# A change to a kernel

A Trainium2 kernel in Tile for eight cores. Each change is traced through the code before it is run; then its result is given, and at the end why.

## The inputs

From the reference program:

~~~python
kernel_name = 'mk_macaron_d1_jaxref_r8_f5131b'
~~~

The reference program's inputs, by name, type and shape, before any split over the cores:

~~~text
L0_attn_hidden_states: bfloat16 [4, 512, 256]
L0_attn_w_qkv: bfloat16 [768, 256]
L0_attn_w_o: bfloat16 [256, 256]
L0_ffn_Wg: bfloat16 [256, 8]
L0_ffn_w1: bfloat16 [8, 256, 1024]
L0_ffn_w2: bfloat16 [8, 1024, 256]
~~~

## The kernel

This version passes the check below. Parts that the changes do not touch are left out, as marked.

~~~python
import ml_dtypes
import numpy as np
import concourse.bass as bass
import concourse.tile as tile
from concourse import mybir
from concourse.libnrt import (
    CoreAddress,
    get_dma_mask_from_physical,
    logical_to_physical_core_id,
)
F32 = mybir.dt.float32
BF = mybir.dt.bfloat16
ALU = mybir.AluOpType
AF = mybir.ActivationFunctionType
AX = mybir.AxisListType
E = 8
NS = 88
TS = 7 * NS
PIECES = [(q, min(128, TS - q)) for q in range(0, TS, 128)] + [(TS, NS)]
CAP = 640.0
NEG = -30000.0
def input_shard_spec():
    return {"L0_attn_hidden_states": (("core_a", "core_b"), None, None)}
def _tables():
# ... lines 25 to 41 left out
    for c in range(8):
        b, h = c // 2, c % 2
        own = [4 * b + h, 4 * b + 3 - h]
        glob = [4 * (r // 2) + (r % 2 if t == 0 else 3 - r % 2) for r in range(8) for t in range(2)]
        for t in range(2):
            core[c, :, t * 16 : (t + 1) * 16] = [
                float(g < own[t] and not (t == 1 and g == own[0])) for g in glob
            ]
        core[c, :, 32] = h
        core[c, :, 33] = 1 - h
        core[c, :, 34] = 0.0 if h else NEG
        core[c, :, 35] = NEG if h else 0.0
        core[c, :, 36] = -((p % 32) == 16).astype(np.float32)
        core[c, :, 37] = p
        core[c, :, 38] = p + 128
        core[c, :, 39] = 1e-5
    return bf.astype(ml_dtypes.bfloat16), core
def _route(arm, rank):
    dst = logical_to_physical_core_id(arm.logical - arm.logical % 8 + rank, arm.node_id_4)
    a = CoreAddress.from_physical(dst)
    return dict(pid=a.pnc, routing_id=a.rid, dma_engine_mask=get_dma_mask_from_physical(arm.pa.phys, dst))
def kernel(tc: tile.TileContext, ins: dict, outs: list) -> None:
    nc = tc.nc
# ... lines 65 to 67 left out
    wg_d = ins["L0_ffn_Wg"]
    w1_d = ins["L0_ffn_w1"]
    w2_d = ins["L0_ffn_w2"]
    out = outs[0]
    tb_np, core_np = _tables()
    tb_d = nc.inline_tensor(tb_np, name="tb")
    core_d = nc.inline_tensor(core_np, name="coretab")
    V, S, P, G = nc.vector, nc.scalar, nc.tensor, nc.gpsimd
    from contextlib import ExitStack
    with ExitStack() as st:
        const = st.enter_context(tc.sbuf_pool(name="const", bufs=1))
        wk = st.enter_context(tc.sbuf_pool(name="wk", bufs=2))
        ps = st.enter_context(tc.psum_pool(name="ps", bufs=1))
        turns = {}
        def bank(ring, shape, dt):
            k = turns[ring] = turns.get(ring, -1) + 1
            return ps.tile(shape, dt, tag=f"A{ring[k % len(ring)]}", bufs=1, name="pA")
        def pA(shape, dt=F32):
            return bank((0, 1, 2, 3, 4, 5), shape, dt)
        pA6 = pA
        def pM(shape, dt=F32):
            return bank((0, 1, 2), shape, dt)
        def pX(shape, dt=F32):
            return bank((3, 4, 5), shape, dt)
        def pC(shape, dt=F32):
            return ps.tile(shape, dt, tag="C", bufs=2, name="pC")
        fin = const.tile([128, 8, 2, 256], BF, name="fin")
        cntR = [const.tile([1, 8, 16], F32, name=f"cntR{i}") for i in range(2)]
        recvT = const.tile([128, 2, 256], BF, name="recvT")
        wB = [const.tile([128, 2048], BF, name=f"wB{e}") for e in range(E)]
        cc = st.enter_context(
            tc.collective(
                replica_groups=[list(range(8))],
                shared_outs=[fin[:], cntR[0][:], cntR[1][:], recvT[:]] + [w[:] for w in wB[2:]],
                sems=19,
            )
        )
        S.preload_act_table_set("natural_log_exp_and_others")
        pid = nc.sync.partition_id()
        h = pid % 2
        xt = const.tile([128, 2, 256], BF, name="xt")
        nc.sync.dma_start(xt[:, 0, :], x_d[0, bass.ds(h * 128, 128), :])
        nc.sync.dma_start(xt[:, 1, :], x_d[0, bass.ds(384 - h * 128, 128), :])
        tb = const.tile([128, tb_np.shape[1]], BF, name="tb")
        nc.scalar.dma_start(tb[:], tb_d[:, :])
        wg = const.tile([128, 2, E], BF, name="wg")
        nc.scalar.dma_start(wg[:], wg_d[:, :].rearrange("(c p) e -> p c e", p=128))
        ct = const.tile([128, 44], F32, name="ct")
        wA = [const.tile([128, 2048], BF, name=f"wA{e}") for e in range(E)]
        w1 = [[w[e][:, 0:1024].rearrange("p (c f) -> p c f", c=2) for w in (wA, wB)] for e in range(E)]
        w2 = [[w[e][:, 1024:2048].rearrange("p (k d) -> p k d", k=4) for w in (wA, wB)] for e in range(E)]
        wqkv = const.tile([128, 6, 256], BF, name="wqkv")
        wo = const.tile([128, 2, 256], BF, name="wo")
        loads = []
        def load(eng, e, own, hh):
            half = hh if own == 0 else 1 - hh
            loads.append(eng.dma_start(w1[e][own], w1_d[e, :, bass.ds(half * 512, 512)].rearrange("(c p) f -> p c f", p=128)))
            loads.append(eng.dma_start(w2[e][own], w2_d[e, bass.ds(half * 512, 512), :].rearrange("(k p) d -> p k d", p=128)))
        load(nc.sync, 0, 0, h)
        load(nc.sync, 0, 1, h)
        load(nc.sync, 1, 0, h)
        nc.sync.dma_start(ct[:], core_d[bass.ds(pid, 1), :, :].rearrange("o p f -> (o p) f"))
        load(nc.sync, 2, 0, h)
        load(nc.sync, 1, 1, h)
        for e in range(3, E):
            load(nc.sync, e, 0, h)
        for k in range(12, len(loads)):
            tc.add_manual_dep(
                loads[k].ins,
                loads[k - 3].ins.name,
                mybir.DependencyInfo(mybir.DependencyClass.Sync, mybir.DependencyReason.DATA),
                reason="leave the queues free for the sends",
            )
        def load_attention(after):
            for d in (
                nc.sync.dma_start(wqkv[:], wqkv_d[:, :].rearrange("(a p) f -> p a f", p=128)),
                nc.sync.dma_start(wo[:], wo_d[:, :].rearrange("(a p) f -> p a f", p=128)),
            ):
                tc.add_manual_dep(
                    d.ins,
                    after.ins.name,
                    mybir.DependencyInfo(mybir.DependencyClass.Sync, mybir.DependencyReason.DATA),
                    reason="behind the expert weights",
                )
        def send_weights(es):
            for arm in tc.SwitchCoreId([mybir.EngineType.Pool], n=128):
                rt = _route(arm, (arm.logical % 8) ^ 1)
                parts = [(e, k, slice(k * 1024, (k + 1) * 1024)) for e in es for k in range(2)]
                for e, k, R in parts:
                    cc.remote_dma(wB[e][:, R], wA[e][:, R], remote_sem=cc.sems[(5 if k == 0 else 11) + e], **rt)
                for e, k, R in parts:
                    cc.wait_inc(cc.sems[(5 if k == 0 else 11) + e], bin(rt["dma_engine_mask"]).count("1"), acquire=[wB[e][:, R]])
        ident = tb[:, 0:128]
        A0 = tb[:, 128:256]
        tri = tb[:, 256:384]
        iota = [tb[:, 384 + t * NS : 384 + (t + 1) * NS] for t in range(2)]
        iota4 = const.tile([128, 2, NS, 4], BF, name="iota4")
        for t in range(2):
            S.copy(iota4[:, t, :, :], iota[t].unsqueeze(2).to_broadcast([128, NS, 4]))
        o = 384 + 2 * NS
        nones = tb[:, o : o + 128]
        ones = tb[:, o + 128 : o + 256]
        eps = const.tile([128, 1], F32, name="eps")
        own_ = const.tile([128, 2, 1], F32, name="own")
        with tc.manual_schedule(engines={mybir.EngineType.DVE}):
            V.memset(eps[:], 1e-5)
            vown = 1 - nc.vector.partition_id() % 2
            V.memset(own_[:, bass.ds(vown, 1), :], 1.0)
        limit = const.tile([1, 1], F32, name="limit")
        V.memset(limit[:], 256.0 - NS)
        onesf = const.tile([1, 128], F32, name="onesf")
        V.memset(onesf[:], 1.0)
        ncs = const.tile([128, E], F32, name="ncs")
# ... lines 181 to 184 left out
        wgc = const.tile([128, 2, E], BF, name="wgc")
        V.scalar_tensor_tensor(wgc[:], ncs[:].unsqueeze(1).to_broadcast([128, 2, E]), 1.0 / 256, wg[:], ALU.mult, ALU.add)
        wogc = const.tile([128, 2, E], BF, name="wogc")
        lgx = const.tile([128, 2, E], F32, name="lgx")
        std1 = const.tile([128, 2], F32, name="std1")
        wqp = const.tile([128, 2, 4, 128], BF, name="wqp")
        wkp = const.tile([128, 2, 4, 128], BF, name="wkp")
        wvT = const.tile([128, 2, 256], BF, name="wvT")
        woT = const.tile([128, 2, 256], BF, name="woT")
        va = const.tile([128, 4, 16, 17], BF, name="va")
        Mp = const.tile([128, 4, 4, 4, 32], BF, name="Mp")
        rep = [const.tile([128, 2, 8], F32, name=f"rep{i}") for i in range(2)]
# ... lines 197 to 202 left out
        def order(first, then):
            tc.add_manual_dep(
                then.ins,
                first.ins.name,
                mybir.DependencyInfo(mybir.DependencyClass.NoSync, mybir.DependencyReason.DATA),
                reason="program order",
            )
        def warm(n, first=None):
            if n:
                pw = pA([128, 512])
                for _ in range(n):
                    m = P.matmul(pw[:], lhsT=wqp[:, 0, 0, :], rhs=wqp[:, 0, :, :], start=True, stop=True)
                    if first is not None:
                        order(first, m)
        def stats():
            mv = wk.tile([128, 2, 2], F32, name="mv")
            rs = wk.tile([128, 2], F32, name="rs")
            def one(t, src):
                stt = wk.tile([128, 6], F32, name="stt")
                V.bn_stats(stt[:], src)
                V.bn_aggr(mv[:, t, :], stt[:])
                S.activation(rs[:, t : t + 1], mv[:, t, 1:2], AF.Ln, bias=eps)
                S.activation(rs[:, t : t + 1], rs[:, t : t + 1], AF.Exp, scale=-0.5)
            return mv, rs, one
        def normalise(t, src, dst, mv, rs):
            return V.tensor_scalar(dst[:, t, :], src[:, t, :], mv[:, t, 0:1], rs[:, t : t + 1], ALU.subtract, ALU.mult)
        def transpose_tile(t, src, dst, copy):
            pt = pA([128, 2, 128], BF)
            for c in range(2):
                P.transpose(pt[:, c, :], src[:, t, c * 128 : (c + 1) * 128], ident)
            copy(dst[:, :, t * 128 : (t + 1) * 128], pt[:])
        def moe_start():
            xT = wk.tile([128, 2, 256], BF, name="xT")
            plg = pC([128, 2, E])
            lg = wk.tile([128, 2, E], F32, name="lg")
            mv, rs, one = stats()
            plast = [None]
            def tile_(t, xb, src):
                transpose_tile(t, xb, xT, S.copy)
                for c in range(2):
                    plast[0] = P.matmul(plg[:, t, :], lhsT=xT[:, c, t * 128 : (t + 1) * 128], rhs=wg[:, c, :], start=c == 0, stop=c == 1)
                one(t, src)
                V.scalar_tensor_tensor(lg[:, t, :], ncs[:], mv[:, t, 0:1], plg[:, t, :], ALU.mult, ALU.add)
            return lg, mv, rs, tile_, plast
        def select(i, lg):
            mx = wk.tile([128, 2, 8], F32, name="mx")
            lgr = wk.tile([128, 2, E], F32, name="lgr")
            un = wk.tile([128, 2, E], BF, name="un")
            def top2():
                V.tensor_copy(rep[i][:, :, 0:2], mx[:, :, 0:2])
                for t in range(2):
                    V.match_replace(lgr[:, t, :], rep[i][:, t, :], lg[:, t, :], -3.0e38)
                return V.tensor_scalar(un[:], lgr[:], -2.9e38, None, ALU.is_gt)
            return mx, un, top2
        def rank(i, start, hot, fill):
            lg, mv, rs, xn, mx, un = start
            pcum = pA([128, 2, E])
            P.matmul(pcum[:, 0, :], lhsT=A0, rhs=un[:, 0, :], start=True, stop=True)
            P.matmul(pcum[:, 1, :], lhsT=A0, rhs=un[:, 1, :], start=True, stop=False)
            P.matmul(pcum[:, 1, :], lhsT=nones, rhs=un[:, 0, :], start=False, stop=True)
            pcnt = pC([1, 3, E])
            P.matmul(pcnt[:, 0:2, :], lhsT=nones[:, 0:1], rhs=un[:], start=True, stop=True)
            for t in range(2):
                counted = P.matmul(pcnt[:, 2, :], lhsT=nones[:, 0:1], rhs=un[:, t, :], start=t == 0, stop=t == 1)
            hot(counted)
            fill[0]()
            rk = wk.tile([128, 2, E], BF, name="rk")
            V.tensor_copy(rk[:], pcum[:])
            cnt = const.tile([1, 16], F32, name=f"cnt{i}")
            S.activation(cnt[:], pcnt[:, 0:2, :].rearrange("p t e -> p (t e)"), AF.Copy, bias=128.0)
            over = const.tile([1, E + 1], F32, name=f"over{i}")
            S.activation(over[:, 0:E], pcnt[:, 2, :], AF.Relu, bias=limit[:], accum_out=over[:, E : E + 1])
            Gh = wk.tile([128, 2, 2, NS, 4], BF, name="Gh", bufs=1)
            for q in range(2):
                for t in range(2):
                    onehot = V.tensor_tensor(
                        Gh[:, t, q, :, :],
                        iota4[:, t, :, :],
                        rk[:, t, q * 4 : q * 4 + 4].unsqueeze(1).to_broadcast([128, NS, 4]),
                        ALU.is_equal,
                    )
                if q == 0:
                    fill[1]()
            return lg, mx, rs, xn, rk, Gh, cnt, over, onehot
        def moe(i, finish, hooks, ranked, resid=None):
            lg, mx, rs, xn, rk, Gh, cnt, over, onehot = ranked
            flag = nc.values_load(over[:, E : E + 1].bitcast(mybir.dt.int32))
            inc = cc.remote_dma_broadcast_einops(cntR[i][:], cnt[:], remote_sem=cc.sems[i], repeat="R p f -> S p R f")
            cc.wait_inc(cc.sems[i], inc, acquire=[cntR[i][:]])
            W = V if i == 0 else G
            if "sends" in hooks:
                hooks["sends"]()
            xg = wk.tile([128, 2, E, NS], BF, name="xg", bufs=1)
            for q in range(2):
                for c in range(2):
                    pg = pA([128, NS, 4])
                    for t in range(2):
                        P.matmul(pg[:], lhsT=xn[:, t, c * 128 : (c + 1) * 128], rhs=Gh[:, t, q, :, :], start=t == 0, stop=t == 1)
                    if c == 0:
                        S.copy(xg[:, c, q * 4 : q * 4 + 4, :], pg[:].rearrange("p s e -> p e s"))
                    else:
                        V.tensor_copy(xg[:, c, q * 4 : q * 4 + 4, :], pg[:].rearrange("p s e -> p e s"))
            ex = wk.tile([128, 2, E], F32, name="ex")
            sm = wk.tile([128, 2], F32, name="sm")
            W.tensor_tensor(ex[:], lg[:], mx[:, :, 0:1].to_broadcast([128, 2, E]), ALU.subtract)
            for t in range(2):
                S.activation(ex[:, t, :], ex[:, t, :], AF.Exp, scale=rs[:, t : t + 1], accum_out=sm[:, t : t + 1])
            gate = wk.tile([128, 2, E], F32, name="gate")
            lpos = wk.tile([128, 2, E], F32, name="lpos")
            gpos = wk.tile([128, 2, E], F32, name="gpos")
            pr = wk.tile([1, 2, E, 16], F32, name="pr")
            def gates():
                order(onehot, V.reciprocal(sm[:], sm[:]))
                W.tensor_tensor(gate[:], ex[:], sm[:].unsqueeze(2).to_broadcast([128, 2, E]), ALU.mult)
                W.tensor_scalar(gate[:], gate[:], 0.5, None, ALU.mult)
                W.tensor_tensor(lpos[:], rk[:], ct[:, 37:39].unsqueeze(2).to_broadcast([128, 2, E]), ALU.add)
                for t in range(2):
                    W.tensor_tensor(
                        pr[:, t, :, :],
                        cntR[i][:].rearrange("o r (t e) -> o e (r t)", e=E),
                        ct[0:1, t * 16 : (t + 1) * 16].unsqueeze(1).to_broadcast([1, E, 16]),
                        ALU.mult,
                    )
            NP = len(PIECES)
            ysb = [wk.tile([128, 256], BF, name=f"ysb{p}", bufs=1) for p in range(NP)]
            GT = wk.tile([128, 2, NP, 128], BF, name="GT", bufs=1)
            yT = wk.tile([128, 2, TS], BF, name="yT", bufs=1)
            hTs = {}
            last = [None]
            def up(e, hf):
                if hf == 0:
                    hTs[e] = wk.tile([128, 8, NS], BF, name="hT", bufs=3)
                ph = pA([128, 4, NS])
                for f in range(4):
                    for c in range(2):
                        P.matmul(ph[:, f, :], lhsT=w1[e][hf][:, c, f * 128 : f * 128 + 128], rhs=xg[:, c, e, :], start=c == 0, stop=c == 1)
                if hf == 0:
                    S.activation(hTs[e][:, 0:4, :], ph[:], AF.Relu)
                else:
                    V.tensor_scalar(hTs[e][:, 4:8, :], ph[:], 0.0, None, ALU.max)
            def down(e):
                py = pA([128, 2, NS])
                for c in range(2):
                    for f in range(8):
                        P.matmul(py[:, c, :], lhsT=w2[e][f // 4][:, f % 4, c * 128 : (c + 1) * 128], rhs=hTs[e][:, f, :], start=f == 0, stop=f == 7)
                last[0] = S.copy(yT[:, :, e * NS : (e + 1) * NS], py[:])
            def turn(p):
                q, n = PIECES[p]
                py = pA([128, 2, 128], BF)
                for c in range(2):
                    P.transpose(py[0:n, c, :], yT[:, c, q : q + n], ident)
                V.tensor_copy(ysb[p][0:n, :], py[0:n, :, :].rearrange("s c d -> s (c d)"))
            def down_last(e):
                py = pA([NS, 256])
                for f in range(8):
                    P.matmul(py[:], lhsT=hTs[e][:, f, :], rhs=w2[e][f // 4][:, f % 4, :], start=f == 0, stop=f == 7)
                S.copy(ysb[NP - 1][0:NS, :], py[:])
            acc = [None, None]
            Gw = wk.tile([128, 2, E, NS], BF, name="Gw", bufs=1)
            def weights():
                off = wk.tile([1, 16], F32, name="off")
                V.tensor_reduce(off[:], pr[:].rearrange("o t e k -> o (t e) k"), AX.X, ALU.add)
                poff = pA([128, 2, E])
                P.matmul(poff[:].rearrange("p t e -> p (t e)"), lhsT=onesf[:], rhs=off[:], start=True, stop=True)
                V.tensor_tensor(gpos[:], poff[:], lpos[:], ALU.add)
                V.scalar_tensor_tensor(gate[:], gpos[:], CAP, gate[:], ALU.is_lt, ALU.mult)
            def gweights(t, q):
                Q = slice(q * 4, q * 4 + 4)
                if i == 0:
                    for e in range(q * 4, q * 4 + 4):
                        S.activation(Gw[:, t, e, :], Gh[:, t, q, :, e - q * 4], AF.Copy, scale=gate[:, t, e : e + 1])
                    return
                W.tensor_tensor(Gw[:, t, Q, :], Gh[:, t, q, :, :].rearrange("p s e -> p e s"), gate[:, t, Q].unsqueeze(2).to_broadcast([128, 4, NS]), ALU.mult)
            def gtrans(t, ps_):
                pgt = pA([128, len(ps_), 128], BF)
                G2 = Gw[:, t, :, :].rearrange("p e s -> p (e s)")
                n = 128 if ps_[-1] < NP - 1 else NS
                for j, p in enumerate(ps_):
                    q = PIECES[p][0]
                    P.transpose(pgt[0:n, j, :], G2[:, q : q + n], ident)
                S.copy(GT[0:n, t, ps_[0] : ps_[-1] + 1, :], pgt[0:n, :, :])
            def combine(p):
                n = PIECES[p][1]
                for t in range(2):
                    if acc[t] is None:
                        acc[t] = pC([128, 256])
                        if resid is not None:
                            P.matmul(acc[t][:], lhsT=ident, rhs=resid[:, t, :], start=True, stop=False)
                    P.matmul(acc[t][:], lhsT=GT[0:n, t, p, :], rhs=ysb[p][0:n, :], start=p == 0 and resid is None, stop=p == NP - 1)
            def overflow():
                with tc.If(flag > 0):
                    xnT = wk.tile([128, 2, 256], BF, name="xnT", bufs=1)
                    for t in range(2):
                        transpose_tile(t, xn, xnT, S.copy)
                    mk = wk.tile([128, 2, E], F32, name="mk", bufs=1)
                    V.tensor_scalar(mk[:], lpos[:], NS - 0.5, None, ALU.is_gt)
                    V.tensor_tensor(mk[:], mk[:], gate[:], ALU.mult)
                    ov = wk.tile([1, E], F32, name="ov", bufs=1)
                    V.scalar_tensor_tensor(ov[:], iota[0][0:1, 0:E], 1.0 / 1024, over[:, 0:E], ALU.mult, ALU.add)
                    om = wk.tile([1, 8], F32, name="om", bufs=1)
                    oi = wk.tile([1, 8], mybir.dt.uint32, name="oi", bufs=1)
                    V.max(om[:], ov[:])
                    V.max_index(oi[:], om[:], ov[:])
                    og = wk.tile([1, E], F32, name="og", bufs=1)
                    oc = wk.tile([1, 1], F32, name="oc", bufs=1)
                    on = wk.tile([1, 1], mybir.dt.int32, name="on", bufs=1)
                    V.tensor_scalar(og[:], over[:, 0:E], 0.5, None, ALU.is_gt)
                    V.tensor_reduce(oc[:], og[:], AX.X, ALU.add)
                    V.tensor_copy(on[:], oc[:])
                    count = nc.values_load(on[:], min_val=0, max_val=E)
                    with tc.For_i(0, count, 1) as k:
                        e = nc.values_load(
                            oi[:, bass.ds(k, 1)].bitcast(mybir.dt.int32),
                            engines=[mybir.EngineType.SP, mybir.EngineType.DVE],
                            min_val=0,
                            max_val=E - 1,
                        )
                        u1 = wk.tile([128, 2, 1024], BF, name="u1", bufs=1)
                        u2 = wk.tile([128, 8, 256], BF, name="u2", bufs=1)
                        nc.sync.dma_start(u1[:], w1_d[bass.ds(e, 1), :, :].rearrange("o (c p) f -> p (o c) f", p=128))
                        nc.sync.dma_start(u2[:], w2_d[bass.ds(e, 1), :, :].rearrange("o (k p) d -> p (o k) d", p=128))
                        me = wk.tile([128, 2], F32, name="me", bufs=1)
                        V.tensor_copy(me[:].unsqueeze(2), mk[:, :, bass.ds(e, 1)])
                        hO = wk.tile([128, 8, 256], BF, name="hO", bufs=1)
                        for q in range(4):
                            ph = pA([128, 2, 256])
                            for f in range(2):
                                for c in range(2):
                                    P.matmul(ph[:, f, :], lhsT=u1[:, c, (q * 2 + f) * 128 : (q * 2 + f + 1) * 128], rhs=xnT[:, c, :], start=c == 0, stop=c == 1)
                            S.activation(hO[:, q * 2 : q * 2 + 2, :], ph[:], AF.Relu)
                        for t in range(2):
                            py = pA([128, 256])
                            for f in range(8):
                                P.matmul(py[:], lhsT=hO[:, f, t * 128 : (t + 1) * 128], rhs=u2[:, f, :], start=f == 0, stop=f == 7)
                            yO = wk.tile([128, 256], BF, name="yO", bufs=1)
                            S.activation(yO[:], py[:], AF.Copy, scale=me[:, t : t + 1])
                            P.matmul(acc[t][:], lhsT=ident, rhs=yO[:], start=False, stop=True, skip_group_check=True)
            late = i == 0
            GW, TA, TB, C0 = (2, 3, 5, 5) if late else (0, 2, 3, 4)
            todo = []
            done = 0
            up(0, 0)
            up(0, 1)
            for e in range(E):
                if e + 1 < E:
                    up(e + 1, 0)
                    if not late:
                        up(e + 1, 1)
                if e == 0:
                    gates()
                if e >= C0:
                    for p in todo:
                        combine(p)
                    todo = []
                while done < NP - 1 and PIECES[done][0] + PIECES[done][1] <= e * NS:
                    turn(done)
                    todo.append(done)
                    done += 1
                if e + 1 < E:
                    down(e)
                else:
                    down_last(e)
                if late and e + 1 < E:
                    up(e + 1, 1)
                if e == GW:
                    weights()
                    gweights(0, 0)
                    if not late:
                        gweights(1, 0)
                        gweights(0, 1)
                        gweights(1, 1)
                elif late and GW < e < GW + 4:
                    gweights(*[None, (1, 0), (0, 1), (1, 1)][e - GW])
                if e == TA:
                    gtrans(0, [0, 1])
                    gtrans(1, [0, 1])
                if e == TB:
                    gtrans(0, [2, 3, 4])
                    gtrans(1, [2, 3, 4])
                    gtrans(0, [5])
                    gtrans(1, [5])
                if e in hooks:
                    hooks[e](last[0])
            for p in todo:
                combine(p)
            combine(NP - 1)
            overflow()
            for t in range(2):
                finish(t, acc[t])
        def attn_weights(js, pA=pA):
            for j in js:
                dst = (wqp, wkp, wvT, woT)[j]
                pt = pA([128, 2, 256], BF)
                for c in range(2):
                    for a in range(2):
                        src = wo[:, a, :] if j == 3 else wqkv[:, j * 2 + a, :]
                        P.transpose(pt[:, c, a * 128 : (a + 1) * 128], src[:, c * 128 : (c + 1) * 128], ident)
                if j < 2:
                    dv = dst[:].rearrange("p c g (r j) -> p (c g r) j", j=32)[:, :, 0:16]
                    sv = pt[:].rearrange("p c (n j) -> p (c n) j", j=16)
                    if j == 0:
                        S.mul(dv, sv, 0.25)
                    else:
                        S.copy(dv, sv)
                else:
                    S.copy(dst[:], pt[:])
        x1 = const.tile([128, 2, 256], F32, name="x1")
        mv1, rs1, one1 = stats()
        def fin1(t, acc):
            one1(t, acc[:])
            S.copy(x1[:, t, :], acc[:])
        with tc.manual_schedule(engines={mybir.EngineType.Pool}):
            start = moe_start()
            lg0, mv0, rs0, tile0, plast0 = start
            for t in range(2):
                tile0(t, xt, xt[:, t, :])
            mx0, un0, top2 = select(0, lg0)
            for t in range(2):
                V.max(mx0[:, t, :], lg0[:, t, :])
            sel = top2()
            xn0 = wk.tile([128, 2, 256], BF, name="xn")
            for t in range(2):
                order(sel, normalise(t, xt, xn0, mv0, rs0))
            warm(3, plast0[0])
            ranked0 = rank(0, (lg0, mv0, rs0, xn0, mx0, un0), lambda m: warm(2, m), (lambda: None,) * 2)
            moe(0, fin1, {"sends": lambda: send_weights(range(2, E)), 5: load_attention}, ranked0, xt)
        xn1 = const.tile([128, 2, 256], BF, name="xn1")
        xn1T = const.tile([128, 2, 256], BF, name="xn1T")
        lo, hi = (0, 1), (2, 3)
        def bias(rs_, pool=None):
            pb = {}
            for r in rs_:
                pb[r] = (pool or pA)([128, 4, 128])
                P.matmul(pb[r][:], lhsT=ident, rhs=tri.unsqueeze(1).to_broadcast([128, 4, 128]), start=True, stop=False, skip_group_check=True)
            return pb
        attn_weights((0, 1))
        pb0 = bias(lo, pC)
        warm(4)
        for t in range(2):
            normalise(t, x1, xn1, mv1, rs1)
            transpose_tile(t, xn1, xn1T, S.copy if t == 0 else V.tensor_copy)
        attn_weights((2, 3))
        for arm in tc.SwitchCoreId([mybir.EngineType.Pool], n=128):
            rt = _route(arm, (arm.logical % 8) ^ 1)
            cc.remote_dma(recvT[:], xn1T[:], remote_sem=cc.sems[2], **rt)
            cc.wait_inc(cc.sems[2], bin(rt["dma_engine_mask"]).count("1"), acquire=[recvT[:]])
        qT = const.tile([128, 4, 256], BF, name="qT")
        kT = const.tile([128, 4, 4, 128], BF, name="kT")
        negone = ct[:, 36:37]
        def kproj(half, gg, pA=pA):
            srcT = xn1T if half == 0 else recvT
            pk = pA([128, 2, 256])
            for g2 in range(2):
                for c in range(2):
                    P.matmul(pk[:, g2, :], lhsT=wkp[:, c, gg * 2 + g2, :], rhs=srcT[:, c, :], start=c == 0, stop=c == 1)
            dk = kT[:, gg * 2 : gg * 2 + 2, half * 2 : half * 2 + 2, :].rearrange("p g t k -> p g (t k)")
            if half == 0:
                V.tensor_scalar(dk, pk[:], negone, None, ALU.add)
            else:
                S.activation(dk, pk[:], AF.Identity, bias=negone)
        def vproj(half, pA=pA):
            srcT = xn1T if half == 0 else recvT
            pv = pA([128, 2, 256])
            for t in range(2):
                for c in range(2):
                    P.matmul(pv[:, t, :], lhsT=srcT[:, c, t * 128 : (t + 1) * 128], rhs=wvT[:, c, :], start=c == 0, stop=c == 1)
            S.copy(va[:, half * 2 : half * 2 + 2, :, 0:16], pv[:].rearrange("p t (n j) -> p t n j", j=16))
        def qproj(gg):
            pq = pA([128, 2, 256])
            for g2 in range(2):
                for c in range(2):
                    P.matmul(pq[:, g2, :], lhsT=wqp[:, c, gg * 2 + g2, :], rhs=xn1T[:, c, :], start=c == 0, stop=c == 1)
            S.copy(qT[:, gg * 2 : gg * 2 + 2, :], pq[:])
        for gg in range(2):
            kproj(0, gg)
            qproj(gg)
        X_, Y_ = slice(0, 128), slice(128, 256)
        mT = const.tile([128, 4, 4], F32, name="mT")
        qV = const.tile([128, 4, 128], BF, name="qV")
        kV = const.tile([128, 4, 128], BF, name="kV")
        vaV = const.tile([128, 16, 17], BF, name="vaV")
# ... lines 584 to 587 left out
        def sbank(r, masked, pool=pM):
            if masked:
                return bias((r,), pool)[r]
            return pool([128, 4, 128])
        def run(*jobs, idle=None):
            if idle is not None:
                idle = idle[jobs[0][1] // 2]
            for g in range(4):
                for pb, r, lq, kt_, masked in jobs:
                    R = slice(32 * r, 32 * r + 32)
                    P.matmul(pb[:, g, :], lhsT=lq(R, g), rhs=kt_(R, g), start=not masked, stop=(g == 3) if masked else True, skip_group_check=masked)
                if idle is not None:
                    R = slice(64, 96) if jobs[0][1] < 2 else slice(0, 32)
                    P.matmul(idle.bank[:, 272:400], lhsT=wqp[R, 0, 0, :], rhs=wqp[R, 0, 1, :], start=True, stop=True, skip_group_check=True)
        def top(pb, dst, r):
            V.tensor_reduce(dst(r), pb[:], AX.X, ALU.max)
        def turn_max(n, hot=0, with_=None):
            bank_ = pM([128, 512])
            if with_:
                with_(bank_)
            pm = bank_[:, 0:256].bitcast(BF).rearrange("p (g k) -> p g k", g=4)
            for _ in range(hot):
                P.matmul(bank_[:, 288:512], lhsT=wqp[:, 0, 0, :], rhs=wqp[:, 0, :, :].rearrange("p g r -> p (g r)")[:, 0:224], start=True, stop=True, skip_group_check=True)
            for g in range(4):
                P.transpose(pm[:, g, :], Mp[:, n, g, :, :].rearrange("p r j -> p (r j)"), ident)
            return pm
        def qaug(n, pm, src):
            dst = const.tile([128, 4, 128], BF, name=f"qa{n}")
            V.tensor_tensor(dst[:], pm, src, ALU.add)
            return dst
        def xjob(r, kt_, qa):
            return (pX([128, 4, 128]), r, kt_, lambda R, g: qa[R, g, :], False)
        def expo(job, masked):
            PT = wk.tile([128, 4, 128], BF, name="PT", bufs=12)
            S.activation(PT[:], job[0][:], AF.Exp)
            if masked:
                G.affine_select(PT[:], PT[:], pattern=[[0, 4], [1, 128]], compare_op=ALU.is_ge, fill=0.0, base=0, channel_multiplier=-1)
            return PT
        def pv(o, r, *pts):
            for g in range(4):
                hd = 4 * g + r
                for n, (PT, vr) in enumerate(pts):
                    P.matmul(o.o[:, hd, :], lhsT=PT[:, g, :], rhs=vr(hd), start=n == 0, stop=n == len(pts) - 1)
        class Acc:
            def __init__(self, pool=pC):
                self.bank = pool([128, 512])
                self.o = self.bank[:, 0:272].rearrange("p (n j) -> p n j", j=17)
            def hot(self, n):
                for _ in range(n):
                    P.matmul(self.bank[:, 272:512], lhsT=wqp[:, 0, 0, :], rhs=wqp[:, 0, :, :].rearrange("p g r -> p (g r)")[:, 0:240], start=True, stop=True, skip_group_check=True)
        def kt(n):
            return lambda R, g: kT[R, g, n, :]
        def qt(sl):
            return lambda R, g: qT[R, g, sl]
        def vrow(n):
            return lambda hd: va[:, n, hd, :]
        def mdst(n):
            return lambda r: Mp[:, n, :, r, 16]
# ... lines 646 to 648 left out
        oS = const.tile([128, 2, 272], F32, name="oS")
        oS4 = [oS[:, t, :].rearrange("p (n j) -> p n j", j=17) for t in range(2)]
        oW = const.tile([128, 16, 17], F32, name="oW")
        alV = const.tile([128, 1, 4, 4], F32, name="alV")
        mX = const.tile([128, 4, 4], F32, name="mX")
        al = const.tile([128, 4, 4, 4], F32, name="al")
        ET = mybir.EngineType
        def scaled(eng, dst, src, al_):
            eng.tensor_tensor(dst, src, al_.rearrange("p g r -> p (g r)").unsqueeze(2).to_broadcast([128, 16, 17]), ALU.mult)
        vV = lambda hd: vaV[:, hd, :]
        with tc.manual_schedule(engines={ET.PE, ET.DVE, ET.Activation, ET.Pool}):
# ... lines 660 to 684 left out
            def early(bank_):
                for n in range(2):
                    lx = bank_[:, 256 + n * E : 256 + (n + 1) * E]
                    wx = bank_[:, 256 + (n + 2) * E : 256 + (n + 3) * E]
                    for c in range(2):
                        P.matmul(lx, lhsT=xn1T[:, c, n * 128 : (n + 1) * 128], rhs=wgc[:, c, :], start=c == 0, stop=c == 1, skip_group_check=True)
                    for c in range(2):
                        P.matmul(wx, lhsT=wo[:, c, n * 128 : (n + 1) * 128], rhs=wgc[:, c, :], start=c == 0, stop=c == 1, skip_group_check=True)
                    parts.append((lx, wx))
# ... lines 694 to 709 left out
            hots = iter((1, 1, 1, 1, 0, 1, 0, 0, 1, 1))
            def step(r, sb, lq, kS, masked, dst, kX, qa, xmask, res):
                jx = xjob(r ^ 1, kX, qa)
                run((sb, r, lq, kS, masked), jx, idle=(oY, oX))
                oY.hot(next(hots))
                res[r ^ 1] = expo(jx, xmask)
                return lambda: top(sb, dst, r)
# ... lines 717 to 738 left out
            def pair(rs_, kX, qa, res, idle, pools=(pX, pX)):
                j = {r: (pool([128, 4, 128]), r, kX, lambda R, g: qa[R, g, :], False) for r, pool in zip(rs_, pools)}
                run(*j.values(), idle=idle)
                for r in rs_:
                    res[r] = expo(j[r], False)
# ... lines 744 to 776 left out
            attn = const.tile([128, 2, 256], BF, name="attn")
            rc = const.tile([128, 2, 16], F32, name="rc")
            attnT = const.tile([128, 2, 256], BF, name="attnT")
            x2 = const.tile([128, 2, 256], F32, name="x2")
            x2b = const.tile([128, 2, 256], BF, name="x2b")
            mv2, rs2, one2 = stats()
            lg2 = wk.tile([128, 2, E], F32, name="lg")
            xn2 = wk.tile([128, 2, 256], BF, name="xn")
            mx2, un2, top2 = select(1, lg2)
            pos, plg = [None, None], [None, None]
            def attend(t):
                V.reciprocal(rc[:, t, :], oS4[t][:, :, 16])
                V.tensor_tensor(
                    attn[:, t, :].rearrange("p (n j) -> p n j", j=16), oS4[t][:, :, 0:16], rc[:, t, :].unsqueeze(2).to_broadcast([128, 16, 16]), ALU.mult
                )
                transpose_tile(t, attn, attnT, S.copy)
            def project(t):
                plg[t] = pC([128, E])
                pos[t] = pA([128, 256])
                for c in range(2):
                    P.matmul(plg[t][:], lhsT=attnT[:, c, t * 128 : (t + 1) * 128], rhs=wogc[:, c, :], start=c == 0, stop=c == 1)
                for c in range(2):
                    m = P.matmul(pos[t][:], lhsT=attnT[:, c, t * 128 : (t + 1) * 128], rhs=woT[:, c, :], start=c == 0, stop=c == 1)
                return m
            def logits2(t):
                V.tensor_tensor(lg2[:, t, :], plg[t][:], lgx[:, t, :], ALU.add)
            def residual(t):
                V.tensor_tensor(x2b[:, t, :], pos[t][:], x1[:, t, :], ALU.add)
                one2(t, x2b[:, t, :])
            turns[(0, 1, 2, 3, 4, 5)] = 2
            idle = pA([128, 512])
            def hot(n):
                for _ in range(n):
                    P.matmul(idle[:, 0:240], lhsT=wqp[:, 0, 0, :], rhs=wqp[:, 0, :, :].rearrange("p g r -> p (g r)")[:, 0:240], start=True, stop=True)
# ... lines 811 to 827 left out
            def fill0():
                one2(1, x2b[:, 1, :])
                normalise(0, x2b, xn2, mv2, rs2)
# ... lines 831 to 835 left out
        def fin2(t, acc):
            V.tensor_tensor(fin[:, 0, t, :], acc[:], x2[:, t, :], ALU.add)
            for arm in tc.SwitchCoreId([mybir.EngineType.Pool], n=128):
                r = arm.logical % 8
                if r:
                    cc.remote_dma(fin[:, r, t, :], fin[:, 0, t, :], remote_sem=cc.sems[3 + t], **_route(arm, 0))
                else:
                    tot = 0
                    for q in range(1, 8):
                        src = logical_to_physical_core_id(arm.logical + q, arm.node_id_4)
                        tot += bin(get_dma_mask_from_physical(src, arm.pa.phys)).count("1")
                    cc.wait_inc(cc.sems[3 + t], tot, acquire=[fin[:, :, t, :]])
        moe(1, fin2, {}, ranked2)
        ov = out[:, :, :].rearrange("b (t p) d -> p b t d", p=128)
# ... lines 850 to 855 left out
~~~

## The check

Each version is built for the chip and then run in the instruction-level simulator with its race detector on. The run must end, and the outputs must be finite and agree with the reference within bounds. A version can fail by a data race, a semaphore race, a deadlock, NaN or inf, wrong values, a read of memory that it has not written, or a refusal by the build. The simulator fills memory that was never written with NaN and refuses most reads of bytes that still belong to an earlier tile. Tile gives a tile its slot at its first write; tiles of one tag take their slots in the order in which the code first writes them, while other ready work may be reordered; a deadlock over slots is found when the kernel is built. The race detector takes semaphore waits and drains, with what follows from them, as order. Queue order serves between TensorE's matmuls and transposes, except in the row-tile case below; on another engine it does not order a compute instruction's write after an earlier compute instruction's read, whatever the distance. It also counts as data races, when nothing orders them, two engines on one PSUM bank and 32-partition quadrant, reads included; two matmuls from different row tiles of one tiling mode into one bank and quadrant; and two Pool instructions in which different Q7 cores both read or both write the same 16 partitions, the cores being counted from each operand's start partition. A wait on an engine's compute instruction covers its earlier compute instructions. Most reads of SBUF or PSUM bytes last written under another tensor's name are refused, padding included.

## Change 1, to the kernel above

~~~diff
--- before.py
+++ after.py
@@ -98,8 +98,8 @@
         cc = st.enter_context(
             tc.collective(
                 replica_groups=[list(range(8))],
-                shared_outs=[fin[:], cntR[0][:], cntR[1][:], recvT[:]] + [w[:] for w in wB[2:]],
-                sems=19,
+                shared_outs=[fin[:], cntR[0][:], cntR[1][:], recvT[:]] + [w[:] for w in wB],
+                sems=21,
             )
         )
         S.preload_act_table_set("natural_log_exp_and_others")
@@ -119,19 +119,14 @@
         wqkv = const.tile([128, 6, 256], BF, name="wqkv")
         wo = const.tile([128, 2, 256], BF, name="wo")
         loads = []
-        def load(eng, e, own, hh):
-            half = hh if own == 0 else 1 - hh
-            loads.append(eng.dma_start(w1[e][own], w1_d[e, :, bass.ds(half * 512, 512)].rearrange("(c p) f -> p c f", p=128)))
-            loads.append(eng.dma_start(w2[e][own], w2_d[e, bass.ds(half * 512, 512), :].rearrange("(k p) d -> p k d", p=128)))
-        load(nc.sync, 0, 0, h)
-        load(nc.sync, 0, 1, h)
-        load(nc.sync, 1, 0, h)
+        def load(e):
+            loads.append(nc.sync.dma_start(w1[e][0], w1_d[e, :, bass.ds(h * 512, 512)].rearrange("(c p) f -> p c f", p=128)))
+            loads.append(nc.sync.dma_start(w2[e][0], w2_d[e, bass.ds(h * 512, 512), :].rearrange("(k p) d -> p k d", p=128)))
+        load(0)
         nc.sync.dma_start(ct[:], core_d[bass.ds(pid, 1), :, :].rearrange("o p f -> (o p) f"))
-        load(nc.sync, 2, 0, h)
-        load(nc.sync, 1, 1, h)
-        for e in range(3, E):
-            load(nc.sync, e, 0, h)
-        for k in range(12, len(loads)):
+        for e in range(1, E):
+            load(e)
+        for k in range(6, len(loads)):
             tc.add_manual_dep(
                 loads[k].ins,
                 loads[k - 3].ins.name,
@@ -154,9 +149,9 @@
                 rt = _route(arm, (arm.logical % 8) ^ 1)
                 parts = [(e, k, slice(k * 1024, (k + 1) * 1024)) for e in es for k in range(2)]
                 for e, k, R in parts:
-                    cc.remote_dma(wB[e][:, R], wA[e][:, R], remote_sem=cc.sems[(5 if k == 0 else 11) + e], **rt)
+                    cc.remote_dma(wB[e][:, R], wA[e][:, R], remote_sem=cc.sems[5 + 8 * k + e], **rt)
                 for e, k, R in parts:
-                    cc.wait_inc(cc.sems[(5 if k == 0 else 11) + e], bin(rt["dma_engine_mask"]).count("1"), acquire=[wB[e][:, R]])
+                    cc.wait_inc(cc.sems[5 + 8 * k + e], bin(rt["dma_engine_mask"]).count("1"), acquire=[wB[e][:, R]])
         ident = tb[:, 0:128]
         A0 = tb[:, 128:256]
         tri = tb[:, 256:384]
@@ -316,6 +311,9 @@
                 W.tensor_tensor(gate[:], ex[:], sm[:].unsqueeze(2).to_broadcast([128, 2, E]), ALU.mult)
                 W.tensor_scalar(gate[:], gate[:], 0.5, None, ALU.mult)
                 W.tensor_tensor(lpos[:], rk[:], ct[:, 37:39].unsqueeze(2).to_broadcast([128, 2, E]), ALU.add)
+                if i:
+                    others()
+            def others():
                 for t in range(2):
                     W.tensor_tensor(
                         pr[:, t, :, :],
@@ -329,9 +327,21 @@
             yT = wk.tile([128, 2, TS], BF, name="yT", bufs=1)
             hTs = {}
             last = [None]
-            def up(e, hf):
+            def up(e, hf, split=False):
                 if hf == 0:
                     hTs[e] = wk.tile([128, 8, NS], BF, name="hT", bufs=3)
+                if split:
+                    for k in range(2):
+                        ph = pA([128, 2, NS])
+                        for f in range(2):
+                            for c in range(2):
+                                P.matmul(ph[:, f, :], lhsT=w1[e][hf][:, c, (k * 2 + f) * 128 : (k * 2 + f + 1) * 128], rhs=xg[:, c, e, :], start=c == 0, stop=c == 1)
+                        dst = hTs[e][:, hf * 4 + k * 2 : hf * 4 + k * 2 + 2, :]
+                        if k:
+                            S.activation(dst, ph[:], AF.Relu)
+                        else:
+                            V.tensor_scalar(dst, ph[:], 0.0, None, ALU.max)
+                    return
                 ph = pA([128, 4, NS])
                 for f in range(4):
                     for c in range(2):
@@ -352,26 +362,27 @@
                 for c in range(2):
                     P.transpose(py[0:n, c, :], yT[:, c, q : q + n], ident)
                 V.tensor_copy(ysb[p][0:n, :], py[0:n, :, :].rearrange("s c d -> s (c d)"))
-            def down_last(e):
-                py = pA([NS, 256])
-                for f in range(8):
-                    P.matmul(py[:], lhsT=hTs[e][:, f, :], rhs=w2[e][f // 4][:, f % 4, :], start=f == 0, stop=f == 7)
-                S.copy(ysb[NP - 1][0:NS, :], py[:])
+            yl = [None]
+            def down_last(e, halves=(0, 1)):
+                if halves[0] == 0:
+                    yl[0] = pA([NS, 256])
+                for f in range(halves[0] * 4, halves[-1] * 4 + 4):
+                    P.matmul(yl[0][:], lhsT=hTs[e][:, f, :], rhs=w2[e][f // 4][:, f % 4, :], start=f == 0, stop=f == 7)
+                if halves[-1] == 1:
+                    S.copy(ysb[NP - 1][0:NS, :], yl[0][:])
             acc = [None, None]
             Gw = wk.tile([128, 2, E, NS], BF, name="Gw", bufs=1)
-            def weights():
+            def offsets():
                 off = wk.tile([1, 16], F32, name="off")
                 V.tensor_reduce(off[:], pr[:].rearrange("o t e k -> o (t e) k"), AX.X, ALU.add)
                 poff = pA([128, 2, E])
                 P.matmul(poff[:].rearrange("p t e -> p (t e)"), lhsT=onesf[:], rhs=off[:], start=True, stop=True)
+                return poff
+            def weights(poff):
                 V.tensor_tensor(gpos[:], poff[:], lpos[:], ALU.add)
                 V.scalar_tensor_tensor(gate[:], gpos[:], CAP, gate[:], ALU.is_lt, ALU.mult)
             def gweights(t, q):
                 Q = slice(q * 4, q * 4 + 4)
-                if i == 0:
-                    for e in range(q * 4, q * 4 + 4):
-                        S.activation(Gw[:, t, e, :], Gh[:, t, q, :, e - q * 4], AF.Copy, scale=gate[:, t, e : e + 1])
-                    return
                 W.tensor_tensor(Gw[:, t, Q, :], Gh[:, t, q, :, :].rearrange("p s e -> p e s"), gate[:, t, Q].unsqueeze(2).to_broadcast([128, 4, NS]), ALU.mult)
             def gtrans(t, ps_):
                 pgt = pA([128, len(ps_), 128], BF)
@@ -437,54 +448,85 @@
                             yO = wk.tile([128, 256], BF, name="yO", bufs=1)
                             S.activation(yO[:], py[:], AF.Copy, scale=me[:, t : t + 1])
                             P.matmul(acc[t][:], lhsT=ident, rhs=yO[:], start=False, stop=True, skip_group_check=True)
-            late = i == 0
-            GW, TA, TB, C0 = (2, 3, 5, 5) if late else (0, 2, 3, 4)
             todo = []
-            done = 0
-            up(0, 0)
-            up(0, 1)
-            for e in range(E):
-                if e + 1 < E:
-                    up(e + 1, 0)
-                    if not late:
-                        up(e + 1, 1)
-                if e == 0:
-                    gates()
-                if e >= C0:
-                    for p in todo:
-                        combine(p)
-                    todo = []
-                while done < NP - 1 and PIECES[done][0] + PIECES[done][1] <= e * NS:
-                    turn(done)
-                    todo.append(done)
-                    done += 1
-                if e + 1 < E:
-                    down(e)
-                else:
-                    down_last(e)
-                if late and e + 1 < E:
-                    up(e + 1, 1)
-                if e == GW:
-                    weights()
-                    gweights(0, 0)
-                    if not late:
-                        gweights(1, 0)
-                        gweights(0, 1)
-                        gweights(1, 1)
-                elif late and GW < e < GW + 4:
-                    gweights(*[None, (1, 0), (0, 1), (1, 1)][e - GW])
-                if e == TA:
-                    gtrans(0, [0, 1])
-                    gtrans(1, [0, 1])
-                if e == TB:
+            done = [0]
+            def turns_(e):
+                while done[0] < NP - 1 and PIECES[done[0]][0] + PIECES[done[0]][1] <= e * NS:
+                    turn(done[0])
+                    todo.append(done[0])
+                    done[0] += 1
+            def combines():
+                while todo:
+                    combine(todo.pop(0))
+            if i == 0:
+                with tc.manual_schedule(engines={mybir.EngineType.PE, mybir.EngineType.DVE, mybir.EngineType.Activation}):
+                    up(0, 0)
+                    up(0, 1)
+                    for e in range(E - 1):
+                        up(e + 1, 0)
+                        turns_(e)
+                        if e == 0:
+                            gates()
+                        if e == 3:
+                            weights(poff)
+                            gweights(0, 0)
+                        if e == 4:
+                            gweights(1, 0)
+                        if e == 5:
+                            gweights(0, 1)
+                            gtrans(0, [0, 1])
+                            gtrans(1, [0, 1])
+                        if e == 6:
+                            gweights(1, 1)
+                            combines()
+                        down(e)
+                        if e in hooks:
+                            hooks[e](last[0])
+                        if e == 2:
+                            others()
+                        if e < 6:
+                            up(e + 1, 1)
+                        if e == 2:
+                            poff = offsets()
                     gtrans(0, [2, 3, 4])
                     gtrans(1, [2, 3, 4])
+                    down_last(7, (0,))
+                    turns_(7)
                     gtrans(0, [5])
                     gtrans(1, [5])
-                if e in hooks:
-                    hooks[e](last[0])
-            for p in todo:
-                combine(p)
+                    combines()
+                    up(7, 1, split=True)
+                    down_last(7, (1,))
+            else:
+                up(0, 0)
+                up(0, 1)
+                for e in range(E):
+                    if e + 1 < E:
+                        up(e + 1, 0)
+                        up(e + 1, 1)
+                    if e == 0:
+                        gates()
+                    if e >= 4:
+                        combines()
+                    turns_(e)
+                    if e + 1 < E:
+                        down(e)
+                    else:
+                        down_last(e)
+                    if e == 0:
+                        weights(offsets())
+                        for q in range(2):
+                            for t in range(2):
+                                gweights(t, q)
+                    if e == 2:
+                        gtrans(0, [0, 1])
+                        gtrans(1, [0, 1])
+                    if e == 3:
+                        gtrans(0, [2, 3, 4])
+                        gtrans(1, [2, 3, 4])
+                        gtrans(0, [5])
+                        gtrans(1, [5])
+                combines()
             combine(NP - 1)
             overflow()
             for t in range(2):
@@ -511,21 +553,26 @@
         def fin1(t, acc):
             one1(t, acc[:])
             S.copy(x1[:, t, :], acc[:])
-        with tc.manual_schedule(engines={mybir.EngineType.Pool}):
-            start = moe_start()
-            lg0, mv0, rs0, tile0, plast0 = start
-            for t in range(2):
-                tile0(t, xt, xt[:, t, :])
-            mx0, un0, top2 = select(0, lg0)
-            for t in range(2):
-                V.max(mx0[:, t, :], lg0[:, t, :])
-            sel = top2()
-            xn0 = wk.tile([128, 2, 256], BF, name="xn")
-            for t in range(2):
-                order(sel, normalise(t, xt, xn0, mv0, rs0))
-            warm(3, plast0[0])
-            ranked0 = rank(0, (lg0, mv0, rs0, xn0, mx0, un0), lambda m: warm(2, m), (lambda: None,) * 2)
-            moe(0, fin1, {"sends": lambda: send_weights(range(2, E)), 5: load_attention}, ranked0, xt)
+        pool_order = ExitStack()
+        pool_order.enter_context(tc.manual_schedule(engines={mybir.EngineType.Pool}))
+        send_weights([0])
+        start = moe_start()
+        lg0, mv0, rs0, tile0, plast0 = start
+        for t in range(2):
+            tile0(t, xt, xt[:, t, :])
+        mx0, un0, top2 = select(0, lg0)
+        for t in range(2):
+            V.max(mx0[:, t, :], lg0[:, t, :])
+        sel = top2()
+        xn0 = wk.tile([128, 2, 256], BF, name="xn")
+        for t in range(2):
+            order(sel, normalise(t, xt, xn0, mv0, rs0))
+        warm(3, plast0[0])
+        ranked0 = rank(0, (lg0, mv0, rs0, xn0, mx0, un0), lambda m: warm(2, m), (lambda: None,) * 2)
+        def sends():
+            send_weights(range(1, E))
+            pool_order.close()
+        moe(0, fin1, {"sends": sends, 5: load_attention}, ranked0, xt)
         xn1 = const.tile([128, 2, 256], BF, name="xn1")
         xn1T = const.tile([128, 2, 256], BF, name="xn1T")
         lo, hi = (0, 1), (2, 3)
~~~

### Trace

1. The diff, hunk by hunk.
 - `shared_outs` takes all eight `wB`; `sems` goes from 19 to 21.
 - `load` fills only own halves `wA[e]`; `ct` is loaded after expert 0; the chain of deps starts at k = 6.
 - `send_weights` semaphores become `5 + 8 * k + e`.
 - `gates` splits, with the `pr` part moved into `others()`.
 - `up` gains `split`: two `[128, 2, NS]` banks.
 - `down_last` takes `halves` and keeps its bank in `yl`.
 - `weights` splits into `offsets()` and `weights(poff)`; `gweights` for i = 0 moves from ACT to `W`.
 - The expert loop is rewritten: for i = 0 under a manual schedule of PE, DVE and ACT, with new places for `turns_`, `gtrans` and `combines`; for i = 1 much as before.
 - The Pool manual schedule becomes `pool_order`, closed in `sends`; `send_weights([0])` comes first, and experts 1..7 later.

2. Semaphores. Indices 0 and 1 serve the counts, 2 `recvT`, 3 and 4 `fin`. For k = 0, 5 + e runs 5..12; for k = 1, 13 + e runs 13..20. The top index is 20 and `sems=21`. The old constant 19 agrees too: 11 + 7 = 18. No index is used twice, since `send_weights` covers [0] once and 1..7 once. Distinct.

3. Who now writes `wB[0]` and `wB[1]`? The local loads with `own == 1` are gone. The peer, rank ^ 1, sends `wA[e]`, which holds its half h' = 1 - h, which is what the local load fetched (`half = 1 - hh`). The wait has `acquire=[wB[e][:, R]]`, and both buffers are now in `shared_outs`. The bytes have a writer and a wait.

4. Could Pool hang? Order: send both parts of expert 0, wait on 5 and 13, then the count broadcast, then sends 1..7, then their waits. Each core issues its sends before its waits, and a send reads its own `wA[e]`, loaded by SP with no dependence on Pool. Load k waits on load k - 3, always earlier on SP. `load_attention` waits for the yT copy of expert 5, which needs the weights of experts 0..5; those loads stand earlier on SP. No cycle is seen. `pool_order.close()` runs before the inner manual schedule opens, so the two do not overlap.

5. Does a held bank collide with the ring of six `pA` banks? `poff` is allocated at the end of e = 2. Before `weights(poff)` at e = 3 come `up(4, 0)` and one `turn`: two allocations, so its bank is not reused. `yl` is allocated by `down_last(7, (0,))`. Then come `turns_(7)` (one bank), two `gtrans` for piece 5 (two), and `up(7, 1, split=True)` (two): five in all. The sixth would return to the bank of `yl`, but `down_last(7, (1,))` takes none. So `yl` keeps its bank, and its `start` at f = 0 is the only clear there. This closes by exactly one bank.

6. hT and pr. `hT` has three slots; experts e and e + 1 are live together, so two are in use. `pr` is written in `others()` at e = 2, before `offsets()` at the end of the same trip. `gate` and `lpos` are written at e = 0, and first used in `weights` at e = 3. `ct` is loaded before them. `gweights` for i = 0 on DVE reads `Gh` and `gate` from SBUF, legal. Written before read.

7. Pieces. TS = 616, so PIECES = (0,128), (128,128), (256,128), (384,128), (512,104), (616,88), NP = 6. `turns_(e)` takes a piece when its end is at most 88e:
 - e = 2: 176, piece 0 (end 128).
 - e = 3: 264, piece 1 (end 256).
 - e = 4: 352, none (end 384).
 - e = 5: 440, piece 2.
 - e = 6: 528, piece 3 (end 512).
 - after the loop, `turns_(7)`: 616, piece 4.
 Each reads only yT columns of finished experts: for piece 2, 384 columns, after `down(4)` wrote up to 440. `ysb` is sound.

8. What stands in `todo` when `combines()` first runs? In trip e = 6 the order is `up(7, 0)`, `turns_(6)`, then `gweights(1, 1)` and `combines()`. No earlier trip empties `todo`. So `todo` is [0, 1, 2, 3], and `while todo: combine(todo.pop(0))` takes all four.

9. Are the GT blocks there? `combine(p)` has `lhsT=GT[0:n, t, p, :]`. GT is written only in `gtrans`, by `S.copy(GT[0:n, t, ps_[0] : ps_[-1] + 1, :], ...)`. Before this point the calls are `gtrans(0, [0, 1])` and `gtrans(1, [0, 1])` at e = 5: blocks 0 and 1 only. `gtrans(0, [2, 3, 4])` and its t = 1 twin stand after the `for` loop. So `combine(2)` and `combine(3)` read GT[:, t, 2, :] and GT[:, t, 3, :] before anything writes them.
 The former loop had TB = 5, so blocks 2, 3, 4 were transposed at the end of trip 5; at e = 6 piece 2 was then combined with its weights present. The new order lost that.

10. Could scheduling repair it? PE is under a manual schedule, so the combine matmuls go out before the later transposes. Apart from that, dependencies are tracked from access history in program order: the later `S.copy` into GT is a write after this read, and is made to wait for it. The read therefore precedes the write on every schedule. GT is `bufs=1` in `wk`, and this is its first tile; its slot opened at the e = 5 copy, which wrote only pieces 0 and 1 of each t. Blocks 2 and 3 hold bytes that no instruction under this name wrote: NaN fill, or a refused read.

11. The remainder. For i = 1, `gtrans [2,3,4]` stands at the end of e = 3 and the first `combines()` is at e = 4 with pieces 0 and 1, so that branch is in order. After the loop of i = 0, `combines()` handles piece 4, whose GT block is written by then, and `combine(5)` follows `gtrans [5]`. `acc` takes both C slots after `plg` and `pcnt` are read. No earlier stop appears.

12. Weighing. Semaphores, weight exchange and bank turns hold. The certain fault is in the first MoE at e = 6: matmuls of pieces 2 and 3 use unwritten GT blocks as the stationary operand. This should be met as a read of never-written memory; should the simulator let the read through, the NaN would spread through `acc` into `x1`, so E is the second possibility. The forecast is a failure by an unwritten read.

Verdict before the run: it reads memory that it has not written, or goes out of bounds (chance of passing: 3 in 100).

### Result

The version read memory that it had not written, or went out of bounds.

~~~text
concourse.bass_interp.WorkerFailure: Worker process crashed during simulation: 1 (exit code 1), 3 (exit code 1), 4 (exit code 1), 5 (exit code 1), 6 (exit code 1), 7 (exit code 1)
Worker 1 raised RuntimeError: Attempt to read data for sbuf tensor GT_4408 (id: 80) accessed memory that's uninitialized
(The other workers' errors are in this exception's `raised`, and on stderr.)
~~~

## Trying a fix

Step 9 found it: worker 1's uninitialized GT_4408 (id: 80) is the GT whose blocks 2 and 3 `combines()` reads at e = 6. The repair must hold pieces 2 and 3 until `gtrans [2, 3, 4]`; popping two pieces there keeps the new transpose place.

~~~diff
--- before.py
+++ after.py
@@ -479,5 +479,6 @@
                         if e == 6:
                             gweights(1, 1)
-                            combines()
+                            for _ in range(2):
+                                combine(todo.pop(0))
                         down(e)
                         if e in hooks:
~~~

At e = 6 `todo` is [0, 1, 2, 3], so two pops use only GT blocks 0 and 1. After the loop blocks 2 to 5 are transposed, then pieces 2, 3 and 4 are combined, and piece 5 last. Accumulators use C banks, so the five allocations after `yl` stay five. The remaining risk is a second fault behind the crash, in the split last expert or the weight exchange; the traced counts make that unlikely. Chance of passing: 88 in 100.

The patched version passed the check.

The patch cures the fault: the two pops at e = 6 use GT blocks 0 and 1, and the rest wait for their `gtrans` calls. The pass, not repeated on a chip, bears this out, but tests no other hunk alone. The patch gives up combining pieces 2 and 3 inside the loop. The code also allows the `gtrans` of [2, 3, 4] between `gweights(1, 1)` and the full `combines()`.

## Why change 1 failed

The deciding rule, no read of memory that the version has not written, comes from the check and the message. Before the change, the drain in a trip stood ahead of that trip's `turn`, so a piece was combined a trip later at the earliest: pieces 0 and 1 in trip 5, behind the transposes of `TA`, and pieces 2 and 3 in trips 6 and 7, behind those of `TB`. A chip would be harmed too: by the code, the matmul multiplies whatever bytes those blocks hold and accumulates the product into `acc`.

The trace in hindsight. The forecast was right, by the true cause. Steps 8 and 9 decided it.

Step 4 rests on a false reading: "send both parts of expert 0, wait on 5 and 13, then the count broadcast". `cc.wait_inc` by default executes nothing and holds no engine; later accesses to the acquired `wB` slices wait. Its finding of no Pool hang is unharmed.

Recounted and right: top semaphore 20 of 21, five banks between `yl` and the end of the split `up`, and the six pieces. The patched version differs from the failing one only in how `todo` is drained at e = 6, and it passes, so the doubts over the weight exchange and the banks are closed for this check.

To carry over. When a loop's transposes and its consuming matmuls are moved separately, list for each drain which pieces are queued and which blocks have been written, piece by piece.
